# A change to a kernel

A Trainium2 kernel in raw Bass. Each change is traced through the code before it is run; then its result is given, and at the end why.

## The inputs

From the reference program:

~~~python
kernel_name = 'mk_adaln_d2_jaxref_r8_4572e6'
~~~

The reference program's inputs, by name, type and shape:

~~~text
L0_attn_x: float32 [2, 1024, 128]
L0_attn_W_r: float32 [128, 128]
L0_attn_b_r: float32 [128]
L0_attn_W_k: float32 [128, 128]
L0_attn_b_k: float32 [128]
L0_attn_W_v: float32 [128, 128]
L0_attn_b_v: float32 [128]
L0_attn_W_td: float32 [128, 128]
L0_attn_b_td: float32 [128]
L0_attn_global_decay: float32 [128]
L0_ffn_wqkv: float32 [2, 128, 1536]
L0_ffn_q_scale: float32 [2, 64]
L0_ffn_k_scale: float32 [2, 64]
L0_ffn_wo: float32 [2, 512, 128]
L0_ffn_ln_g: float32 [2, 128]
L0_ffn_ln_b: float32 [2, 128]
L0_ffn_w1: float32 [2, 128, 682]
L0_ffn_b1: float32 [2, 682]
L0_ffn_w2: float32 [2, 341, 128]
L0_ffn_b2: float32 [2, 128]
L0_c: float32 [2, 128]
L0_wmod: float32 [128, 768]
L1_attn_nu_log: float32 [64]
L1_attn_theta_log: float32 [64]
L1_attn_gamma_log: float32 [64]
L1_attn_B_re: float32 [64, 128]
L1_attn_B_im: float32 [64, 128]
L1_attn_C_re: float32 [128, 64]
L1_attn_C_im: float32 [128, 64]
L1_attn_D: float32 [128, 128]
L1_ffn_router_w: float32 [8, 128]
L1_ffn_router_bias: float32 [8]
L1_ffn_sw1: float32 [128, 256]
L1_ffn_sw3: float32 [128, 256]
L1_ffn_sw2: float32 [256, 128]
L1_ffn_ew1: float32 [8, 128, 128]
L1_ffn_ew2: float32 [8, 128, 128]
L1_c: float32 [2, 128]
L1_wmod: float32 [128, 768]
~~~

## The kernel

This version passes the check below. Parts that the changes do not touch are left out, as marked.

~~~python
from contextlib import ExitStack
import numpy as np
import concourse.bass as bass
from concourse import mybir
F32 = mybir.dt.float32
BF16 = mybir.dt.bfloat16
I32 = mybir.dt.int32
ALU = mybir.AluOpType
ACT = mybir.ActivationFunctionType
AX = mybir.AxisListType
P = 128
B, T = 2, 1024
NTOK = B * T
NT = NTOK // P
GW = 512
NG = NTOK // GW
GPB = NG // B
TPG = GW // P
LAYERS = 2
H, DH = 8, 64
W = 64
INNER = H * DH
# ... lines 23 to 25 left out
SEQ = 16
NCH = T // SEQ
PASSES = 4
EPS = 1e-5
# ... lines 30 to 36 left out
SA, CA, GA, SB, CB, GB = range(6)
class Steps:
    def __init__(self, eng, sem):
        self.eng, self.sem, self.base, self.n = eng, sem, 0, 0
    def did(self, ins):
        ins.then_inc(self.sem, 1)
        self.n += 1
    def sync(self):
        self.eng.wait_ge(self.sem, self.base + self.n)
    def one(self, ins):
        self.did(ins)
        self.sync()
    def enter(self, i, per):
        self.start, self.per = self.base + self.n, per
        self.base, self.n = self.start + i * per, 0
    def leave(self, times):
        assert self.n == self.per, (self.n, self.per)
        self.base, self.n = self.start + times * self.per, 0
def program(nc, a, out):
    with ExitStack() as ctx:
        def sb(name, shape, dt=F32):
            return ctx.enter_context(nc.sbuf_tensor(name, shape, dt))
# ... lines 59 to 68 left out
        wqkv = sb("wqkv", [P, 3 * INNER])
# ... lines 70 to 78 left out
        before = sb("before", [P, NE, NE])
# ... lines 80 to 82 left out
        half = sb("half", [P, 16])
        mod = sb("mod", [P, 2, 6, 2])
# ... lines 85 to 90 left out
        x_cm = sb("x_cm", [P, NTOK])
        z = sb("z", [P, NTOK])
        hsA = sb("hsA", [P, NTOK])
# ... lines 94 to 96 left out
        ek, gek, ekv, sab, sbb, _, rsg = (big[:, i, :] for i in range(7))
        oT = big[:, 0:4, :]
        hsM = big[:, 4, :]
        ew1 = big[:, 6, 0:NE * P].rearrange("p (e n) -> p e n", e=NE)
        ew2 = big[:, 6, NE * P:].rearrange("p (e n) -> p e n", e=NE)
        tcos = big[:, 5, T:]
# ... lines 103 to 112 stand in the diff
        rb = sb("rb", [P, 2 * INNER])
        qkn = sb("qkn", [P, 2 * INNER])
        ssq = sb("ssq", [P, 16])
# ... lines 116 to 123 left out
        ph = vAB[:, :, :, :].rearrange("p k u n -> p (k u n)").rearrange("p (j b c) -> p j b c", j=SEQ, b=B)
        cur = z[:, :].rearrange("p (j b c) -> p j b c", j=SEQ, b=B)
        sums = sb("sums", [P, 2, H])
        orc = sb("orc", [P, H])
        osb = sb("osb", [P, INNER])
        gel = sb("gel", [P, 2, GW])
        hg = sb("hg", [P, 3, GW])
        vst = sb("vst", [P, B, NCH])
        cend = sb("cend", [P, B, NCH])
# ... lines 133 to 138 stand in the diff
        psO = ps("psO", [P, 2, GW])
# ... lines 140 to 146 stand in the diff
            dve dve_b act_own pool_own fallback fallback_b rope_ready tabs_phase tabs_ready z_ready hsA_ready
            k_mm q_mm sq_k sq_q ssq_k ssq_q rope_k rope_q sum_k sum_q ssq_max rn_ready q_ready k_ready
            v_fill v_evac qT_fill qT_evac kT_fill kT_evac pT_fill pT_evac oT_fill oT_evac
            s_done negmax p_ready pv_done va_up0 va_up1 va_low0 va_low1 o_norm
# ... lines 151 to 156 left out
        def gsl(g):
            return slice(g * GW, (g + 1) * GW)
        def bof(g):
            return g // GPB
        def ln_no(stage, g):
            return stage * NG + g
# ... lines 163 to 187 left out
        def by_chunk(row, g):
            return row[:, gsl(g)].rearrange("p (c j) -> p c j", j=SEQ)
        def of_group(steps, g, first):
            at = first + g % GPB * (NCH // GPB)
            return steps[:, :, bof(g), at:at + NCH // GPB].rearrange("p j c -> p c j")
        def tile(i):
            return slice(i * P, (i + 1) * P)
        LEAD = 3
        def has(i):
            return 0 <= i < NT
# ... lines 198 to 219 left out
        def _(sp):
            xr = a["x"].rearrange("b t d -> (b t) d").rearrange("(n p) d -> p n d", p=P)
            for g in range(NG):
                sp.dma_start(xt[:, g * TPG:(g + 1) * TPG, :], xr[:, g * TPG:(g + 1) * TPG, :]).then_inc(s[f"ld_x{g}"], 16)
                if g == 0:
                    sp.dma_start(wmod[:, 0, :], a["wmod"][:, 0, :]).then_inc(s["ld_wm0"], 16)
            sp.dma_start(wrkv[:, :, :], a["wrkv"]).then_inc(s["ld_wr"], 16)
            sp.dma_start(identb[:, :], a["identb"]).then_inc(s["ld_wa"], 16)
            sp.dma_start(ropeb[:, :, :, :], a["rope"]).then_inc(s["ld_wa"], 16)
            sp.dma_start(masks[:, :, :, :], a["masks"]).then_inc(s["ld_wa"], 16)
            sp.dma_start(qks[:, :, :, :], a["qks"].to_broadcast([P, 2, 2, DH])).then_inc(s["ld_wa"], 16)
            sp.dma_start(wmod[:, 1, :], a["wmod"][:, 1, :]).then_inc(s["ld_wm1"], 16)
            sp.dma_start(tvec, a["tvec"].to_broadcast([P, T])).then_inc(s["ld_lru"], 16)
            sp.dma_start(wlru[:, :, :], a["wlru"]).then_inc(s["ld_lru"], 16)
            def v_halves(l, i):
                n, u = l * NT + i, i % 2
                sp.wait_ge(s["v_evac"], n + 1)
                sp.dma_start(vA[0:64, u, :], vB[0:64, u, :]).then_inc(s[f"va_low{u}"], 16)
                if has(i + 1):
# ... lines 239 to 244 stand in the diff
                sp.dma_start(wqkv[:, :], a["wqkv"][l]).then_inc(s["ld_wq"], 16)
                if l:
                    sp.wait_ge(s["z_ready"], NG * l)
                sp.dma_start(wo[:, :, :], a["wo"][l].rearrange("(c p) n -> p c n", p=P)).then_inc(s["ld_wl"], 16)
                sp.dma_start(w1[:, :], a["w1"][l]).then_inc(s["ld_wl"], 16)
                sp.dma_start(w2[:, 0:2, :], a["w2"][l, 0:256, :].rearrange("(c p) n -> p c n", p=P)).then_inc(s["ld_wl"], 16)
                sp.dma_start(w2[0:HID - 256, 2, :], a["w2"][l, 256:HID, :]).then_inc(s["ld_wl"], 16)
                if l == 0:
                    for dst, name in ((wsh[:, :, :], "wsh"), (wsh2[:, :, :], "wsh2"), (wrt[:, :], "wrt"),
                                      (before[:, :, :], "before")):
                        sp.dma_start(dst, a[name]).then_inc(s["ld_moe"], 16)
                    sp.dma_start(rbias[:, :], a["rbias"].to_broadcast([P, NE])).then_inc(s["ld_moe"], 16)
# ... lines 257 to 262 stand in the diff
            for g in range(NG):
                sp.wait_ge(s["out_ready"], TPG * (g + 1))
                sp.dma_start(outr[:, g * TPG:(g + 1) * TPG, :], big[:, 4, gsl(g)].rearrange("p (n d) -> p n d", n=TPG)).then_inc(s["st_out"], 16)
            sp.wait_ge(s["st_out"], 16 * NG)
        @block.scalar
        def _(act):
            act.dma_start(ident[:, :], a["ident"]).then_inc(s["ld_c"], 16)
            act.dma_start(vec[:, :], a["vec"]).then_inc(s["ld_c"], 16)
            own = Steps(act, s["act_own"])
            act.wait_ge(s["ld_c"], 32)
            act.activation(silc[:, :], vec[:, V_C:V_C + 4], ACT.Silu).then_inc(s["silu_c"], 1)
            def ln_norm(n, src=None):
                act.wait_ge(s["ln_rstd"], n + 1)
                if n >= 2:
# ... lines 277 to 284 stand in the diff
            def mixer_norm(g):
                ln_norm(ln_no(0, g), xt[:, g * TPG:(g + 1) * TPG, :])
            def mixer_x(g):
                act.wait_ge(s["xT_fill"], g + 1)
                act.activation(x_cm[:, gsl(g)], psT0[:, :], ACT.Copy).then_inc(s["xT_evac"], 1)
            def load_table(function):
                act.activation(sc[:, 9:10], half[:, 0:1], function).then_inc(s["table"], 1)
            def mixer_out(g):
                if g == 0:
                    act.wait_ge(s["mod_fin"], 1)
# ... lines 295 to 299 left out
            act.wait_ge(s["init"], 2)
            load_table(ACT.Exp)
            mixer_out(0)
            for g in range(NG):
                act.wait_ge(s["kv_mm"], 2 * g + 1)
                own.one(act.activation(ek[:, gsl(g)], psS[:, g % 2, :], ACT.Exp, bias=vec[:, V_BK:V_BK + 1]))
                if g == 0:
                    act.wait_ge(s["sc_ready"], 1)
                act.activation(ek[:, gsl(g)], ek[:, gsl(g)], ACT.Identity, bias=0.0, scale=sc[:, 1:2]).then_inc(s["ek_ready"], 1)
                act.wait_ge(s["ek_ready"], g + 1)
                act.activation(gek[:, gsl(g)], ek[:, gsl(g)], ACT.Identity, bias=sc[:, 3:4], scale=sc[:, 2:3]).then_inc(s["gek_ready"], 1)
# ... lines 311 to 315 left out
            for g in range(NG):
                act.wait_ge(s["r_mm"], g + 1)
                own.one(act.activation(rsg[:, gsl(g)], psQK[:, g % 2, :], ACT.Sigmoid, bias=vec[:, V_BR:V_BR + 1]))
                act.activation(rsg[:, gsl(g)], rsg[:, gsl(g)], ACT.Copy, scale=20.0).then_inc(s["r_ready"], 1)
            act.wait_ge(s["mod_mm"], 2)
            act.activation(modr[:, :], psO[:, 1, 0:12], ACT.Copy).then_inc(s["mod_raw"], 1)
            act.wait_ge(s["table"], 1)
            load_table(ACT.Exp)
            def squares_k(n):
                act.wait_ge(s["rope_k"], 2 * n + 2)
                if n:
                    act.wait_ge(s["ssq_k"], n)
                act.activation(sq[:, INNER:], psQK[:, 1, :], ACT.Square).then_inc(s["sq_k"], 1)
            def squares_q(n):
                act.wait_ge(s["rope_q"], 2 * n + 2)
                if n:
                    act.wait_ge(s["ssq_q"], n)
                act.activation(sq[:, 0:INNER], psQK[:, 0, :], ACT.Square).then_inc(s["sq_q"], 1)
# ... lines 334 to 345 stand in the diff
                act.wait_ge(s["v_fill"], n + 1)
                u = n % 2
                if n >= 2:
                    act.wait_ge(s[f"va_low{u}"], 16 * lows(n - 2))
                    act.wait_ge(s[f"va_up{u}"], 16 * ups(n - 2))
                elif n == 0:
                    act.wait_ge(s["x_mixed"], NG)
                act.activation(vB[:, u, :], psO[:, 1, :], ACT.Copy).then_inc(s["v_evac"], 1)
            def p_turned(n, hb):
                act.wait_ge(s["pT_fill"], 2 * n + hb + 1)
                act.activation(pT[:, 4 * hb:4 * hb + 4, :], four((psT0, psT1)[hb]), ACT.Copy).then_inc(s["pT_evac"], 1)
# ... lines 357 to 364 left out
            def o_turned(n):
                act.wait_ge(s["oT_fill"], n + 1)
                act.activation(oT[:, :, tile(n % NT)], four(psO[:, 0, :]), ACT.Copy).then_inc(s["oT_evac"], 1)
            def exps(n, hb):
                act.wait_ge(s["negmax"], 2 * n + hb + 1)
# ... lines 370 to 378 left out
            def attention(l, i):
                n = l * NT + i
                if has(i):
                    p_turned(n, 0)
                    p_turned(n, 1)
                if i == NT - 1:
                    ln_norm(ln_no(2 + l, 0))
                    mlp_ln_out(l, 0)
                    act.wait_ge(s["table"], GELU_AFTER[l])
# ... lines 388 to 406 stand in the diff
            def mlp_gelus(l, g):
                for j, (o, m) in enumerate(HCH):
                    if j == 1 and g + 1 < NG:
                        ln_norm(ln_no(2 + l, g + 1))
                    elif j and g == NG - 1 and l + 1 == LAYERS:
                        ln_norm(late_ln(0, j - 1))
# ... lines 413 to 417 left out
                    act.activation(gel[0:m, k % 2, :], psS[0:m, k % 2, :], ACT.Gelu, bias=vec[0:m, c:c + 1]).then_inc(s["gelu_done"], 1)
            for l in range(LAYERS):
                for i in range(-LEAD, NT):
                    attention(l, i)
                for g in range(NG):
# ... lines 423 to 426 left out
                    if l and g == 1:
                        act.wait_ge(s["tabs_phase"], 1)
                        act.activation(tcos, tcos, ACT.Sin, scale=TWO_PI).then_inc(s["tabs_ready"], 1)
                        act.activation(tsin[:, :], tsin[:, :], ACT.Sin, scale=sc[:, 8:9]).then_inc(s["tabs_ready"], 1)
                        act.wait_ge(s["table"], 5)
# ... lines 432 to 434 left out
                if l == 0:
                    act.wait_ge(s["table"], 3)
# ... lines 437 to 448 left out
            act.wait_ge(s["mod_fin"], 2)
# ... lines 450 to 462 left out
            act.activation(sq[:, 0:P], psQK[:, 1, 0:P], ACT.Sigmoid).then_inc(s["sig_done"], 1)
            for k in range(3, 2 * NG):
                shared_silu(k)
            act.wait_ge(s["table"], 6)
            load_table(ACT.Gelu)
            for g in range(NG):
                for e in range(NE):
# ... lines 470 to 475 left out
                    act.activation(gel[:, k % 2, :], psQK[:, k % 2, :], ACT.Gelu).then_inc(s["eh_act"], 1)
        @block.gpsimd
        def _(pool):
# ... lines 479 to 493 stand in the diff
                    src = ropeb[:, :, c, :]
                    scl = qks[:, l, c // 2, :]
                    if c % 2 == 0:
                        i = pool.tensor_tensor(dst, src, scl.unsqueeze(1).to_broadcast([P, 8, DH]), ALU.mult)
                    else:
                        r = scl.rearrange("p (a d) -> p a d", a=2)[:, ::-1, :]
                        i = pool.tensor_tensor(dst.rearrange("p n (a d) -> p n a d", a=2),
                                               src.rearrange("p n (a d) -> p n a d", a=2),
# ... lines 502 to 509 left out
            pool.tensor_scalar(sc[:, 3:4], sc[:, 1:2], 1e-6, 0.0, ALU.mult, ALU.add).then_inc(s["sc_ready"], 1)
# ... lines 511 to 519 left out
            def quotient(g):
                c = gsl(g)
                pool.wait_ge(s["rcp_ready"], g + 1)
                pool.tensor_tensor(ekv[:, c], ekv[:, c], gek[:, c], ALU.mult).then_inc(s["quot_ready"], 1)
            def current(g):
                pool.wait_ge(s["quot_ready"], g + 1)
                pool.wait_ge(s["r_ready"], g + 1)
                pool.tensor_tensor(of_group(cur, g, 0), by_chunk(ekv, g), by_chunk(rsg, g), ALU.mult).then_inc(s["cur_ready"], 1)
            for g in range(NG):
                pool.wait_ge(s["gek_ready"], g + 1)
                pool.wait_ge(s["sb_ready"], g + 1)
                pool.tensor_tensor(gek[:, gsl(g)], gek[:, gsl(g)], sbb[:, gsl(g)], ALU.add).then_inc(s["den_ready"], 1)
# ... lines 532 to 584 left out
                ts(wcs[:, 1, :], wlru[:, 3, :], c(11), 0.0, ALU.mult, ALU.add)
            pool.wait_ge(s["r_ready"], NG)
            pool.wait_ge(s["cur_ready"], NG - 1)
# ... lines 588 to 594 stand in the diff
            def rope_sum(n, part):
                r = slice(part * INNER, (part + 1) * INNER)
                o = (ra_q, ra_k)[part][n % 2]
                name = "qk"[part]
                pool.wait_ge(s["rope_" + name], 2 * n + 2)
                pool.tensor_tensor(o, o, rb[:, r], ALU.add).then_inc(s["sum_" + name], 1)
            def norms(n):
# ... lines 602 to 605 left out
                pool.tensor_tensor(rn[:, :], ssq[:, :], half[:, :], ALU.pow).then_inc(s["rn_ready"], 1)
            def k_normed(n):
# ... lines 608 to 611 left out
                pool.tensor_tensor(heads(qkn[:, INNER:]), heads(ra_k[n % 2]), rn[:, 8:16].unsqueeze(2).to_broadcast([P, H, DH]),
                                   ALU.mult).then_inc(s["k_ready"], 1)
            def attention(l, i):
                n = l * NT + i
                if has(i + 2):
# ... lines 617 to 624 stand in the diff
            for l in range(LAYERS):
                for i in range(-LEAD, NT):
                    attention(l, i)
# ... lines 628 to 630 left out
                ln_rstd(ln_no(2 + l, 0))
# ... lines 632 to 649 left out
            def lru_sine(g):
# ... lines 651 to 654 left out
                pool.tensor_tensor(lru_sin[g % 2], z[:, gsl(g)], tsin[:, t], ALU.mult).then_inc(s["lru_m2"], 1)
# ... lines 656 to 666 left out
            ln_rstd(late_ln(1, 2))
            ln_rstd(late_ln(1, 3))
            pool.wait_ge(s["pairs_ready"], 2)
            own.one(pool.tensor_tensor(big4, big4, before[:, :, :].unsqueeze(1).to_broadcast(sh4), ALU.mult))
            pool.tensor_tensor(big4, big4, big5, ALU.add).then_inc(s["better_ready"], 1)
        @block.vector
# ... lines 673 to 688 stand in the diff
                dve.wait_ge(s[f"ld_x{g}"], 16)
                ln_stats(ln_no(0, g), xt[:, g * TPG:(g + 1) * TPG, :])
            mixer_stats(0)
            mixer_stats(1)
            dve.wait_ge(s["ld_c"], 32)
            def modulation(k, bank):
                dve.wait_ge(s[("mod_mm", "mod_raw")[k]], 1)
# ... lines 696 to 703 left out
                dve.tensor_copy(zero[:, 0:1], mod[:, k, 0, 0:1]).then_inc(s["mod_fin"], 1)
            modulation(0, psQK[:, 0, :])
            def ln(n):
                dve.wait_ge(s["ln_t1"], n - NG + 1)
                ln_stats(n, stat_bank(n))
# ... lines 709 to 730 left out
            def at(j):
                return ph[:, j - 1, :, 1:NCH + 1] if j else ph[:, SEQ - 1, :, 0:NCH]
            both = [own, Steps(dve, s["dve_b"])]
            both[1].did(dve.memset(vst[:, 1, :], 0.0))
            def membrane_pass(steps):
                for j in range(SEQ):
                    for b in range(B):
                        steps[b].sync()
                        steps[b].did(dve.scalar_tensor_tensor(out=vst[:, b, :], in0=at(j)[:, b, :], scalar=-0.3,
                                                              in1=cur[:, j, b, :], op0=ALU.mult, op1=ALU.add))
                    for b in range(B):
                        steps[b].sync()
                        steps[b].did(dve.scalar_tensor_tensor(out=at(j + 1)[:, b, :], in0=at(j)[:, b, :], scalar=-1.0,
                                                              in1=vst[:, b, :], op0=ALU.is_lt, op1=ALU.subtract))
# ... lines 745 to 754 left out
            def checked_pass(steps):
                one = steps[0].one
                one(dve.tensor_copy(cend[:, :, :], at(0)))
                membrane_pass(steps)
                for st in steps:
                    st.sync()
                one(dve.tensor_tensor(cend[:, :, :], cend[:, :, :], at(0), ALU.not_equal))
                one(dve.tensor_reduce(cnt[:, 0:1], cend[:, :, :], AX.XY, ALU.add))
                one(dve.transpose(cntT[:, :], cnt[:, :]))
                for q in range(4):
                    steps[0].did(dve.tensor_reduce(cntf[0:1, q:q + 1], cntT[32 * q:32 * q + 1, :], AX.X, ALU.add))
                steps[0].sync()
# ... lines 767 to 774 stand in the diff
                changed = checked_pass(again)
                with dve.If(changed != 0):
                    with dve.Fori(0, NCH) as k:
                        for st in again:
                            st.enter(k, 2 * SEQ)
                        membrane_pass(again)
# ... lines 781 to 799 stand in the diff
                w = GW - (g % GPB == GPB - 1)
                dve.tensor_copy(dst[64:128, o + 1:o + 1 + w], src[64:128, o:o + w]).then_inc(s[name], 1)
            def heads(x):
                return x.rearrange("p (h d) -> p h d", h=H)
            def rope_products(n, part):
                name = "qk"[part]
                dve.wait_ge(s[name + "_mm"], n + 1)
                if n >= 2:
                    dve.wait_ge(s[name + "_ready"], n - 1)
                if n:
                    dve.wait_ge(s["sum_" + name], n)
                r = slice(part * INNER, (part + 1) * INNER)
                o = (ra_q, ra_k)[part][n % 2]
                at8 = n % (NT // B)
                dve.tensor_tensor(heads(o), heads(psQK[:, part, :]),
                                  rope[:, at8, 2 * part, :].unsqueeze(1).to_broadcast([P, H, DH]),
                                  ALU.mult).then_inc(s["rope_" + name], 1)
                dve.tensor_tensor(rb[:, r].rearrange("p (h a d) -> p h a d", h=H, a=2),
                                  psQK[:, part, :].rearrange("p (h a d) -> p h a d", h=H, a=2)[:, :, ::-1, :],
                                  rope[:, at8, 2 * part + 1, :].rearrange("p (a d) -> p a d", a=2).unsqueeze(1)
                                  .to_broadcast([P, H, 2, DH // 2]), ALU.mult).then_inc(s["rope_" + name], 1)
            def sum_squares(n, part):
                name = "qk"[part]
                dve.wait_ge(s["sq_" + name], n + 1)
                if n:
                    dve.wait_ge(s["rn_ready"], n)
                dve.tensor_reduce(ssq[:, 8 * part:8 * part + 8], heads(sq[:, part * INNER:(part + 1) * INNER]),
                                  AX.X, ALU.add).then_inc(s["ssq_" + name], 1)
# ... lines 828 to 831 left out
            def q_normed(n):
                dve.wait_ge(s["rn_ready"], n + 1)
                dve.wait_ge(s["sum_q"], n + 1)
                if n:
                    dve.wait_ge(s["qT_fill"], n)
                dve.tensor_tensor(heads(qkn[:, 0:INNER]), heads(ra_q[n % 2]), rn[:, 0:8].unsqueeze(2).to_broadcast([P, H, DH]),
                                  ALU.mult).then_inc(s["q_ready"], 1)
            def negmax(n, hb):
                dve.wait_ge(s["s_done"], 2 * n + hb + 1)
                dve.tensor_reduce(nmx[:, 4 * hb:4 * hb + 4], psS[:, hb, :].rearrange("p (h k) -> p h k", h=4),
                                  AX.X, ALU.max, negate=True).then_inc(s["negmax"], 1)
            def o_scaled(n):
                dve.wait_ge(s["pv_done"], n + 1)
                own.one(dve.reciprocal(orc[:, :], sums[:, n % 2, :]))
                if n:
                    dve.wait_ge(s["oT_fill"], n)
                dve.tensor_tensor(osb[:, :].rearrange("p (c e d) -> p c e d", c=4, e=2),
# ... lines 849 to 873 stand in the diff
                dve.tensor_tensor(z[:, gsl(g)], z[:, gsl(g)], psQK[:, 0, :], ALU.add).then_inc(s["zmid"], 1)
                dve.wait_ge(s["zmid"], n + 1)
                shifted(hsM, z, g, "hsM_ready")
            def residual(l, g):
                n = l * NG + g
                dve.wait_ge(s["w2_done"], n + 1)
                dve.scalar_tensor_tensor(out=z[:, gsl(g)], in0=w2_bank(l, g), scalar=vec[:, V_B2 + l:V_B2 + l + 1],
# ... lines 881 to 887 stand in the diff
                                             in1=x_cm[:, gsl(g)], op0=ALU.mult, op1=ALU.add).then_inc(s["x_mixed"], 1)
# ... lines 889 to 902 stand in the diff
                    mid(l, 0)
                if has(i):
                    o_scaled(n)
                if i >= NT - 2:
                    mid(l, i - NT + 3)
                if has(i + 3) and i > -LEAD:
                    sum_squares(n + 3, 1)
                    sum_squares(n + 3, 0)
# ... lines 911 to 920 stand in the diff
                def gated(g, j):
                    o, m = HCH[j]
                    n = l * NG + g
# ... lines 924 to 955 left out
            dve.wait_ge(s["x_mixed"], 2 * NG)
            dve.wait_ge(s["mod_fin"], 2)
            def lru_products(g):
# ... lines 959 to 967 left out
                dve.tensor_tensor(lru_half[g % 2], psO[:, 0, :], tsin[:, t], ALU.mult).then_inc(s["bu_half"], 1)
            def lru_scan(g):
# ... lines 970 to 972 left out
                dve.tensor_tensor_scan(z[:, gsl(g)], sc[:, 7:8].to_broadcast([P, GW]), lru_in[g % 2],
                                       0.0 if g % GPB == 0 else z[:, last:last + 1], ALU.mult, ALU.add).then_inc(s["lru_g"], 1)
# ... lines 975 to 1045 left out
            for g in range(NG):
# ... lines 1047 to 1064 left out
                i.then_inc(s["out_ready"], TPG)
        @block.tensor
        def _(pe):
            mm = pe.matmul
# ... lines 1069 to 1072 left out
            def ln_t1(n, src):
                if n > 2 * NG:
                    pe.wait_ge(s["ln_norm"], TPG * stat_before(n))
                four(stat_flat(n), lambda k: src[:, k * P:(k + 1) * P]).then_inc(s["ln_t1"], 1)
            def ln_t2(n):
                pe.wait_ge(s["ln_norm"], TPG * (n + 1))
                if n:
                    pe.wait_ge(s["ln_out"], out_before(n))
                four(out_bank(n), lambda k: lnx[:, n % 2, k, :]).then_inc(s["ln_t2"], 1)
            pe.wait_ge(s["ld_c"], 32)
            def mixer_turn(g):
# ... lines 1084 to 1086 left out
                four(psT0, lambda k: xt[:, g * TPG + k, :]).then_inc(s["xT_fill"], 1)
            def receptance(g):
                if g >= 2:
                    pe.wait_ge(s["r_ready"], g - 1)
                pe.wait_ge(s["mod_fin"], 1)
                mm(psQK[:, g % 2, :], wrkv[:, 0, :], hsA[:, gsl(g)], start=True, stop=True).then_inc(s["r_mm"], 1)
# ... lines 1093 to 1096 left out
            pe.wait_ge(s["silu_c"], 1)
            def modulation(k, bank):
# ... lines 1099 to 1102 left out
                i.then_inc(s["mod_mm"], 1)
# ... lines 1104 to 1108 left out
            for g in range(NG):
                pe.wait_ge(s["ln_out"], ln_no(0, g) + 1)
                if g >= 2:
                    pe.wait_ge(s["ek_ready"], g - 1)
                mm(psS[:, g % 2, :], wrkv[:, 1, :], hsA[:, gsl(g)], start=True, stop=True).then_inc(s["kv_mm"], 1)
                if g >= 2:
                    pe.wait_ge(s["num_ready"], g - 1)
                mm(psO[:, g % 2, :], wrkv[:, 2, :], hsA[:, gsl(g)], start=True, stop=True).then_inc(s["kv_mm"], 1)
                if g + 1 < NG:
                    mixer_turn(g + 1)
                    ln_t2(ln_no(0, g + 1))
            for g in range(NG):
# ... lines 1121 to 1170 stand in the diff
                    pe.wait_ge(s["pT_evac"], 2 * (n - 2) + 2)
                elif i == 1:
                    pe.wait_ge(s["kT_evac"], n)
                    pe.wait_ge(s["qT_evac"], n)
# ... lines 1175 to 1180 stand in the diff
                n = l * NT + i
                for hb in range(2):
                    pe.wait_ge(s["p_ready"], 8 * n + 4 * hb + 4)
                    pe.wait_ge(s[("qT_evac", "kT_evac")[hb]], min(n + 2, (l + 1) * NT))
                    four((psT0, psT1)[hb], lambda k: prob[:, 4 * hb + k, :]).then_inc(s["pT_fill"], 1)
# ... lines 1186 to 1209 left out
            def weigh_v(l, i):
# ... lines 1211 to 1217 left out
                if l and i == 0:
                    pe.wait_ge(s["z_ready"], NG * l)
                elif i == 0:
                    pe.wait_ge(s["ln_out"], ln_no(1, NG - 1) + 1)
# ... lines 1222 to 1226 left out
            def turn_o(l, i):
                n = l * NT + i
                pe.wait_ge(s["o_norm"], n + 1)
                four(psO[:, 0, :], lambda k: osb[:, k * P:(k + 1) * P]).then_inc(s["oT_fill"], 1)
            def out_proj(l, g):
                if g:
                    pe.wait_ge(s["zmid"], l * NG + g)
                for c in range(4):
                    i = mm(psQK[:, 0, :], wo[:, c, :], oT[:, c, gsl(g)], start=(c == 0), stop=(c == 3))
                i.then_inc(s["wo_done"], 1)
            def turn(l, g):
                pe.wait_ge(s["hsM_ready"], 2 * (l * NG + g + 1))
                ln_t1(ln_no(2 + l, g), hsM[:, gsl(g)])
# ... lines 1240 to 1246 stand in the diff
                    pe.wait_ge(s["rope_q"], 2 * NT * (l + 1))
                    pe.wait_ge(s["sq_q"], NT * (l + 1))
                    out_proj(l, 0)
# ... lines 1250 to 1253 left out
                if has(i):
                    turn_p(l, i)
                if has(i + 1):
# ... lines 1257 to 1271 stand in the diff
                if i == NT - 1:
                    ln_t2(ln_no(2 + l, 0))
                if i >= NT - 2:
                    out_proj(l, i - NT + 3)
                if has(i):
                    turn_o(l, i)
            def late_t1(kind, g):
                if kind == 0:
                    pe.wait_ge(s["x_mixed"], NG + g + 1)
# ... lines 1281 to 1283 left out
            for l in range(LAYERS):
                n = l * NT
                if l:
                    pe.wait_ge(s["ln_out"], ln_no(1 + l, NG - 1) + 1)
                    pe.wait_ge(s["gelu_done"], 3 * NG * l)
                    pe.wait_ge(s["hg_done"], 3 * NG * l)
                    pe.wait_ge(s["z_ready"], NG * l - 1)
# ... lines 1291 to 1294 left out
                for g in range(NG):
                    n = l * NG + g
                    if g == NG - 1 and l + 1 < LAYERS:
                        pe.wait_ge(s["ld_wq"], 16 * (l + 2))
                        pe.wait_ge(s["zmid"], n + 1)
                        pe.wait_ge(s["z_ready"], n - 1)
                        proj_qk(l + 1, 0)
                    pe.wait_ge(s["ln_out"], ln_no(2 + l, g) + 1)
                    for j, (o, m) in enumerate(HCH):
# ... lines 1304 to 1311 left out
                        mm(psO[0:m, k % 2, :], w1[:, o:o + m], hn[:, g % 2, :], start=True, stop=True).then_inc(s["a_mm"], 1)
# ... lines 1313 to 1316 left out
                    if n:
                        pe.wait_ge(s["z_ready"], n)
                    if g == NG - 2 and l + 1 < LAYERS:
                        pe.wait_ge(s["ln_norm"], TPG * (ln_no(2 + l, NG - 1) + 1))
# ... lines 1321 to 1474 left out
    before = np.broadcast_to((np.arange(NE)[None, :] < np.arange(NE)[:, None]).astype(np.float32), (P, NE, NE))
# ... lines 1476 to 1526 left out
~~~

## The check

Each version is built for the chip and then run in the instruction-level simulator with its race detector on. The run must end, and the outputs must be finite and agree with the reference within bounds. A version can fail by a data race, a semaphore race, a deadlock, NaN or inf, wrong values, a read of memory that it has not written, or a refusal by the build. The simulator fills memory that was never written with NaN and refuses most reads of bytes that still belong to an earlier tile.

## Change 1, to the kernel above

~~~diff
--- before.py
+++ after.py
@@ -103,10 +103,10 @@
         tsin = sb("tsin", [P, T])
         lnx = sb("lnx", [P, 2, TPG, P])
         st6 = sb("st6", [P, TPG, 6])
-        mv = sb("mv", [P, 2, TPG, 2])
-        nmean = sb("nmean", [P, 2, TPG])
-        nmr = sb("nmr", [P, 2, TPG])
-        rst = sb("rst", [P, 2, TPG])
+        mv = sb("mv", [P, 4, TPG, 2])
+        nmean = sb("nmean", [P, 4, TPG])
+        nmr = sb("nmr", [P, 4, TPG])
+        rst = sb("rst", [P, 4, TPG])
         hn = sb("hn", [P, 2, GW])
         sq = sb("sq", [P, 2 * INNER])
         ra = sb("ra", [P, 4 * INNER])
@@ -133,6 +133,7 @@
         cnt = sb("cnt", [P, 32])
         cntT = sb("cntT", [P, 32])
         cnti = sb("cnti", [1, 8], I32)
+        ones = sb("ones", [P, 1])
         cntf = sb("cntf", [1, 8])
         psQK = ps("psQK", [P, 2, GW])
         psS = ps("psS", [P, 2, GW])
@@ -140,7 +141,7 @@
         psT0 = ps("psT0", [P, GW])
         psT1 = ps("psT1", [P, GW])
         names = """ld_x0 ld_x1 ld_x2 ld_x3 ld_wm0 ld_wm1 ld_ew ld_c ld_wr ld_wa ld_wq ld_wl ld_lru ld_moe ld_out st_out
-            init table edges mod_raw silu_c mod_mm mod_fin sc_ready
+            init table edges mod_raw cnt_ready cnt_sum renewed spk hsA_dma1 hsA_dma2 hsA_dma3 silu_c mod_mm mod_fin sc_ready
             ln_t1 ln_var ln_rstd ln_norm ln_t2 ln_out
             xT_fill xT_evac
             kv_mm num_ready ek_ready gek_ready ekv_ready sb_ready den_ready r_mm r_ready rcp_ready quot_ready cur_ready x_mixed
@@ -239,6 +240,14 @@
                     if n:
                         sp.wait_ge(s["pv_done"], n)
                     sp.dma_start(vA[64:128, 1 - u, :], vB[64:128, u, :]).then_inc(s[f"va_up{u}"], 16)
+            def stack_in(l, g):
+                if l == 0:
+                    sp.wait_ge(s["ln_out"], ln_no(1, g) + 1)
+                else:
+                    sp.wait_ge(s["z_ready"], g + 1)
+                o, w = g * GW, GW - (g % GPB == GPB - 1)
+                sp.dma_start(hsA[0:64, o:o + GW], z[0:64, o:o + GW]).then_inc(s[f"hsA_dma{g}"], 16)
+                sp.dma_start(hsA[64:128, o + 1:o + 1 + w], z[64:128, o:o + w]).then_inc(s[f"hsA_dma{g}"], 16)
             for l in range(LAYERS):
                 if l:
                     sp.wait_ge(s["v_fill"], NT * l)
@@ -257,6 +266,8 @@
                     sp.wait_ge(s["x_mixed"], NG)
                     sp.dma_start(ew1, a["ew1"]).then_inc(s["ld_ew"], 16)
                     sp.dma_start(ew2, a["ew2"]).then_inc(s["ld_ew"], 16)
+                for g in ((1, 2, 3) if l == 0 else (3,)):
+                    stack_in(l, g)
                 for i in range(NT):
                     v_halves(l, i)
             outr = out.rearrange("b t d -> (b t) d").rearrange("(n p) d -> p n d", p=P)
@@ -277,8 +288,8 @@
                     act.wait_ge(s["ln_t2"], n - 1)
                 src = stat_bank(n) if src is None else src
                 for k in range(TPG):
-                    act.activation(lnx[:, n % 2, k, :], src[:, k, :], ACT.Identity, bias=nmr[:, n % 2, k:k + 1],
-                                   scale=rst[:, n % 2, k:k + 1]).then_inc(s["ln_norm"], 1)
+                    act.activation(lnx[:, n % 2, k, :], src[:, k, :], ACT.Identity, bias=nmr[:, n % 4, k:k + 1],
+                                   scale=rst[:, n % 4, k:k + 1]).then_inc(s["ln_norm"], 1)
             def ln_out(n, dst, scale, bias):
                 act.wait_ge(s["ln_t2"], n + 1)
                 act.activation(dst, out_bank(n), ACT.Identity, bias=bias, scale=scale).then_inc(s["ln_out"], 1)
@@ -334,12 +345,14 @@
             def stack_out(g):
                 b = bof(g)
                 ln_out(ln_no(1, g), z[:, gsl(g)], mod[:, 0, CB, b:b + 1], mod[:, 0, SB, b:b + 1])
-            for g in range(NG - 1):
-                ln_norm(ln_no(1, g))
-                stack_out(g)
-                if g == 1:
-                    squares_k(0)
-                    squares_q(0)
+            ln_norm(ln_no(1, 0))
+            stack_out(0)
+            ln_norm(ln_no(1, 1))
+            ln_norm(ln_no(1, 2))
+            stack_out(1)
+            squares_k(0)
+            squares_q(0)
+            ln_norm(ln_no(1, 3))
             def four(bank):
                 return bank.rearrange("p (c t) -> p c t", c=4)
             def v_copy(n):
@@ -388,19 +401,23 @@
                     load_table(ACT.Gelu)
                 if n == 2 - LEAD:
                     stack_out(NG - 1)
-                    v_copy(0)
                 if has(i + 3) and i > -LEAD:
                     squares_k(n + 3)
-                    squares_q(n + 3)
+                    if n == 1 - LEAD:
+                        stack_out(NG - 2)
+                    if i != 2 - LEAD:
+                        squares_q(n + 3)
+                if n == 1 - LEAD:
+                    v_copy(0)
                 if has(i + 1):
                     exps(n + 1, 0)
                     exps(n + 1, 1)
+                if i == 2 - LEAD:
+                    squares_q(n + 3)
                 if has(i + 2):
                     q_turned(n + 2)
                     k_turned(n + 2)
-                    if n == 1 - LEAD:
-                        ln_norm(ln_no(1, NG - 1))
-                    else:
+                    if n != 1 - LEAD:
                         v_copy(n + 2)
                 if has(i):
                     o_turned(n)
@@ -479,15 +496,16 @@
             own = Steps(pool, s["pool_own"])
             pool.memset(half[:, :], -0.5).then_inc(s["init"], 1)
             pool.memset(kT2[:, :, :, :], 0.0).then_inc(s["init"], 1)
-            pool.wait_ge(s["init"], 2)
+            pool.memset(ones[:, :], 1.0).then_inc(s["init"], 1)
+            pool.wait_ge(s["init"], 3)
             def copy(dst, src):
                 return pool.tensor_scalar(dst, src, 1.0, 0.0, ALU.mult, ALU.add)
             def ln_rstd(n):
                 pool.wait_ge(s["ln_var"], n + 1)
-                if n >= 2:
-                    pool.wait_ge(s["ln_norm"], TPG * (n - 1))
-                own.one(pool.tensor_tensor(rst[:, n % 2, :], mv[:, n % 2, :, 1], half[:, 0:TPG], ALU.pow))
-                pool.tensor_tensor(nmr[:, n % 2, :], nmean[:, n % 2, :], rst[:, n % 2, :], ALU.mult).then_inc(s["ln_rstd"], 1)
+                if n >= 4:
+                    pool.wait_ge(s["ln_norm"], TPG * (n - 3))
+                own.one(pool.tensor_tensor(rst[:, n % 4, :], mv[:, n % 4, :, 1], half[:, 0:TPG], ALU.pow))
+                pool.tensor_tensor(nmr[:, n % 4, :], nmean[:, n % 4, :], rst[:, n % 4, :], ALU.mult).then_inc(s["ln_rstd"], 1)
             def rope_tables(l):
                 for c in range(4):
                     dst = rope[:, :, c, :]
@@ -588,7 +606,18 @@
             for k, edge in enumerate((hsA[64:128, T:T + 1], hsA[64:128, 0:1], hsM[64:128, T:T + 1], hsM[64:128, 0:1])):
                 pool.memset(edge, 0.0).then_inc(s["edges"], 1)
                 pool.wait_ge(s["edges"], k + 1)
-            for g in range(NG - 1):
+            pool.wait_ge(s["cnt_ready"], 1)
+            for g in (2, 3):
+                pool.tensor_scalar(by_chunk(ekv, g), of_group(ph, g, 1), -1.0, mod[:, 0, GA, bof(g):bof(g) + 1],
+                                   ALU.is_lt, ALU.mult).then_inc(s["spk"], 1)
+            def add_spikes(g):
+                pool.wait_ge(s["spk"], g - 1)
+                pool.wait_ge(s["x_mixed"], g)
+                pool.tensor_tensor(x_cm[:, gsl(g)], x_cm[:, gsl(g)], ekv[:, gsl(g)], ALU.add).then_inc(s["x_mixed"], 1)
+            add_spikes(2)
+            ln_rstd(ln_no(1, 0))
+            add_spikes(3)
+            for g in range(1, NG):
                 ln_rstd(ln_no(1, g))
             def heads(x):
                 return x.rearrange("p (h d) -> p h d", h=H)
@@ -617,8 +646,6 @@
                     norms(n + 2)
                     pool.wait_ge(s["q_ready"], n + 3)
                     k_normed(n + 2)
-                if n == 1 - LEAD:
-                    ln_rstd(ln_no(1, NG - 1))
                 if has(i + 3):
                     rope_sum(n + 3, 1)
                     rope_sum(n + 3, 0)
@@ -673,16 +700,16 @@
         def _(dve):
             own = Steps(dve, s["dve"])
             def ln_stats(n, src):
-                if n >= 2:
-                    dve.wait_ge(s["ln_norm"], TPG * (n - 1))
+                if n >= 4:
+                    dve.wait_ge(s["ln_norm"], TPG * (n - 3))
                 for k in range(TPG):
                     own.did(dve.bn_stats(st6[:, k, :], src[:, k, :]))
                 own.sync()
                 for k in range(TPG):
-                    own.did(dve.bn_aggr(mv[:, n % 2, k, :], st6[:, k, :]))
+                    own.did(dve.bn_aggr(mv[:, n % 4, k, :], st6[:, k, :]))
                 own.sync()
-                own.did(dve.tensor_scalar(nmean[:, n % 2, :], mv[:, n % 2, :, 0], -1.0, None, ALU.mult))
-                dve.tensor_scalar(mv[:, n % 2, :, 1], mv[:, n % 2, :, 1], EPS, None, ALU.add).then_inc(s["ln_var"], 1)
+                own.did(dve.tensor_scalar(nmean[:, n % 4, :], mv[:, n % 4, :, 0], -1.0, None, ALU.mult))
+                dve.tensor_scalar(mv[:, n % 4, :, 1], mv[:, n % 4, :, 1], EPS, None, ALU.add).then_inc(s["ln_var"], 1)
             own.one(dve.memset(ph[:, :, :, :], 0.0))
             own.one(dve.memset(cnt[:, :], 0.0))
             def mixer_stats(g):
@@ -767,8 +794,24 @@
                 one(dve.tensor_reduce(cntf[0:1, 4:5], cntf[0:1, 0:4], AX.X, ALU.add))
                 one(dve.tensor_copy(cnti[0:1, 0:1], cntf[0:1, 4:5]))
                 return dve.value_load(cnti[0:1, 0:1], min_val=0, max_val=P * B * NCH)
-            changed = checked_pass(both)
+            own.one(dve.tensor_copy(cend[:, :, :], at(0)))
+            membrane_pass(both)
+            for st in both:
+                st.sync()
+            own.one(dve.tensor_tensor(cend[:, :, :], cend[:, :, :], at(0), ALU.not_equal))
+            dve.tensor_reduce(cnt[:, 0:1], cend[:, :, :], AX.XY, ALU.add).then_inc(s["cnt_ready"], 1)
+            def threshold(steps, g):
+                steps.did(dve.tensor_scalar(by_chunk(ekv, g), of_group(ph, g, 1), -1.0, mod[:, 0, GA, bof(g):bof(g) + 1],
+                                            ALU.is_lt, ALU.mult))
+            threshold(own, 0)
+            dve.wait_ge(s["cnt_sum"], 1)
+            own.one(dve.tensor_copy(cnti[0:1, 0:1], psT1[0:1, 0:1]))
+            threshold(own, 1)
+            changed = dve.value_load(cnti[0:1, 0:1], min_val=0, max_val=P * B * NCH)
             with dve.If(changed != 0):
+                dve.wait_ge(s["cnt_ready"], 1)
+                dve.wait_ge(s["spk"], 2)
+                own.sync()
                 again = [Steps(dve, s["fallback"]), Steps(dve, s["fallback_b"])]
                 for b in range(B):
                     again[b].did(dve.memset(vst[:, b, :], 0.0))
@@ -781,19 +824,18 @@
                     for st in again:
                         st.leave(NCH)
                         st.sync()
+                renewed = Steps(dve, s["renewed"])
+                for g in range(NG):
+                    threshold(renewed, g)
+                renewed.sync()
             def add_spikes(g):
-                b = bof(g)
-                own.one(dve.tensor_scalar(by_chunk(ekv, g), of_group(ph, g, 1), -1.0, mod[:, 0, GA, b:b + 1],
-                                          ALU.is_lt, ALU.mult))
                 dve.wait_ge(s["xT_evac"], g + 1)
                 dve.tensor_tensor(x_cm[:, gsl(g)], x_cm[:, gsl(g)], ekv[:, gsl(g)], ALU.add).then_inc(s["x_mixed"], 1)
+            own.sync()
             add_spikes(0)
             add_spikes(1)
-            ln(ln_no(1, 0))
-            add_spikes(2)
-            ln(ln_no(1, 1))
-            add_spikes(3)
-            dve.wait_ge(s["x_mixed"], NG)
+            for g in range(NG):
+                ln(ln_no(1, g))
             def shifted(dst, src, g, name):
                 o = g * GW
                 dve.tensor_copy(dst[0:64, o:o + GW], src[0:64, o:o + GW]).then_inc(s[name], 1)
@@ -849,25 +891,19 @@
                                   psO[:, 0, :].rearrange("p (c e d) -> p c e d", c=4, e=2),
                                   orc[:, :].rearrange("p (e c) -> p c e", e=2).unsqueeze(3).to_broadcast([P, 4, 2, DH]),
                                   ALU.mult).then_inc(s["o_norm"], 1)
-            def stack_in(g):
-                dve.wait_ge(s["ln_out"], ln_no(1, g) + 1)
-                shifted(hsA, z, g, "hsA_ready")
             def qk_first(n):
                 rope_products(n, 1)
                 rope_products(n, 0)
-                if n == 0:
-                    stack_in(1)
                 sum_squares(n, 1)
                 sum_squares(n, 0)
                 clamped(n)
-            stack_in(0)
-            ln(ln_no(1, 2))
+            dve.wait_ge(s["ln_out"], ln_no(1, 0) + 1)
+            shifted(hsA, z, 0, "hsA_ready")
             dve.wait_ge(s["rope_ready"], 4)
             qk_first(0)
-            ln(ln_no(1, 3))
             rope_products(1, 1)
+            rope_products(1, 0)
             q_normed(0)
-            rope_products(1, 0)
             def mid(l, g):
                 n = l * NG + g
                 dve.wait_ge(s["wo_done"], n + 1)
@@ -881,7 +917,8 @@
                                          in1=z[:, gsl(g)], op0=ALU.add, op1=ALU.add).then_inc(s["z_ready"], 1)
                 dve.wait_ge(s["z_ready"], n + 1)
                 if l + 1 < LAYERS:
-                    shifted(hsA, z, g, "hsA_ready")
+                    if g < NG - 1:
+                        shifted(hsA, z, g, "hsA_ready")
                 else:
                     b = bof(g)
                     dve.scalar_tensor_tensor(out=x_cm[:, gsl(g)], in0=z[:, gsl(g)], scalar=mod[:, 0, GB, b:b + 1],
@@ -889,14 +926,23 @@
             def attention(l, i):
                 n = l * NT + i
                 early = i == 1 - LEAD
-                if has(i + 3) and i > -LEAD and not early:
+                if i == 2 - LEAD:
+                    rope_products(n + 3, 1)
+                    negmax(n + 1, 0)
+                    negmax(n + 1, 1)
+                    if l:
+                        q_normed(n + 2)
+                    rope_products(n + 3, 0)
+                    if l == 0:
+                        q_normed(n + 2)
+                elif has(i + 3) and i > -LEAD and not early:
                     rope_products(n + 3, 1)
                     rope_products(n + 3, 0)
-                if has(i + 2) and not early:
+                if has(i + 2) and i > 2 - LEAD:
                     q_normed(n + 2)
                 if i == NT - 2:
                     ln(ln_no(2 + l, 0))
-                if has(i + 1):
+                if has(i + 1) and i > 2 - LEAD:
                     negmax(n + 1, 0)
                     negmax(n + 1, 1)
                 if i == NT - 3:
@@ -911,10 +957,6 @@
                     clamped(n + 3)
                 if early and l:
                     residual(l - 1, NG - 1)
-                elif early:
-                    stack_in(2)
-                elif n == 2 - LEAD:
-                    stack_in(3)
             for l in range(LAYERS):
                 for i in range(-LEAD, NT):
                     attention(l, i)
@@ -1121,50 +1163,64 @@
                 receptance(g)
             pe.wait_ge(s["num_ready"], NG)
             modulation(1, psO[:, 1, :])
+            def stacked(l, i):
+                g = i // TPG
+                if l == 0 and g or g == NG - 1:
+                    pe.wait_ge(s[f"hsA_dma{g}"], 32 * (l + 1))
+                else:
+                    pe.wait_ge(s["hsA_ready"], 2 * (l + g + 1))
+            def proj_part(l, i, part):
+                n = l * NT + i
+                name = "qk"[part]
+                stacked(l, i)
+                if n:
+                    pe.wait_ge(s["rope_" + name], 2 * n)
+                    pe.wait_ge(s["sq_" + name], n)
+                mm(psQK[:, part, :], hsA[:, tile(i)], wqkv[:, part * INNER:(part + 1) * INNER], start=True,
+                   stop=True).then_inc(s[name + "_mm"], 1)
             def proj_qk(l, i):
-                n = l * NT + i
-                pe.wait_ge(s["hsA_ready"], 2 * (l * NG + i // TPG + 1))
-                for part in (1, 0):
-                    name = "qk"[part]
-                    if n:
-                        pe.wait_ge(s["rope_" + name], 2 * n)
-                        pe.wait_ge(s["sq_" + name], n)
-                    mm(psQK[:, part, :], hsA[:, tile(i)], wqkv[:, part * INNER:(part + 1) * INNER], start=True,
-                       stop=True).then_inc(s[name + "_mm"], 1)
+                proj_part(l, i, 1)
+                proj_part(l, i, 0)
             def keep_clock(times, bank):
                 for _ in range(times):
                     mm(bank, identb[:, :], masks[:, 1, 0, :].unsqueeze(1).to_broadcast([P, 4, P]), start=True, stop=True)
             pe.wait_ge(s["xT_evac"], NG)
             pe.wait_ge(s["r_ready"], NG)
             pe.wait_ge(s["ld_wa"], 64)
-            pe.wait_ge(s["dve_b"], 1 + 2 * SEQ * (PASSES - 1) + SEQ + 8)
+            pe.wait_ge(s["dve_b"], 1 + 2 * SEQ * (PASSES - 1) + SEQ)
             keep_clock(12, psO[:, 0, :])
+            pe.wait_ge(s["init"], 3)
+            pe.wait_ge(s["cnt_ready"], 1)
+            mm(psT1[0:1, 0:1], cnt[:, 0:1], ones[:, :], start=True, stop=True).then_inc(s["cnt_sum"], 1)
+            keep_clock(10, psO[:, 0, :])
             def stack_t1(g):
                 pe.wait_ge(s["x_mixed"], g + 1)
                 four(stat_flat(ln_no(1, g)), lambda k: x_cm[:, g * GW + k * P:g * GW + (k + 1) * P]).then_inc(s["ln_t1"], 1)
             stack_t1(0)
             stack_t1(1)
+            keep_clock(2, psT1[:, :])
+            stack_t1(2)
+            keep_clock(8, psT1[:, :])
+            stack_t1(3)
+            ln_t2(ln_no(1, 0))
             keep_clock(4, psT1[:, :])
-            stack_t1(2)
-            keep_clock(2, psT1[:, :])
-            ln_t2(ln_no(1, 0))
-            stack_t1(3)
             pe.wait_ge(s["ld_wq"], 16)
             pe.wait_ge(s["edges"], 4)
-            proj_qk(0, 0)
+            proj_part(0, 0, 1)
             ln_t2(ln_no(1, 1))
+            proj_part(0, 0, 0)
+            ln_t2(ln_no(1, 2))
             proj_qk(0, 1)
-            ln_t2(ln_no(1, 2))
             keep_clock(4, psT1[:, :])
             def proj_v(l, i):
                 n = l * NT + i
-                pe.wait_ge(s["hsA_ready"], 2 * (l * NG + i // TPG + 1))
+                stacked(l, i)
                 if n:
                     pe.wait_ge(s["v_evac"], n)
                 else:
                     pe.wait_ge(s["ln_norm"], TPG * (ln_no(1, NG - 1) + 1))
                 mm(psO[:, 1, :], hsA[:, tile(i)], wqkv[:, 2 * INNER:3 * INNER], start=True, stop=True).then_inc(s["v_fill"], 1)
-            def turn_qk(l, i):
+            def turn_qk(l, i, between=None):
                 n = l * NT + i
                 pe.wait_ge(s["q_ready"], n + 1)
                 if i >= 2:
@@ -1175,6 +1231,8 @@
                 elif n == 0:
                     pe.wait_ge(s["ln_norm"], TPG * (ln_no(1, 2) + 1))
                 four(psT0, lambda k: qkn[:, k * P:(k + 1) * P]).then_inc(s["qT_fill"], 1)
+                if between is not None:
+                    between()
                 pe.wait_ge(s["k_ready"], n + 1)
                 four(psT1, lambda k: qkn[:, INNER + k * P:INNER + (k + 1) * P]).then_inc(s["kT_fill"], 1)
             def turn_p(l, i):
@@ -1240,7 +1298,7 @@
             def attention(l, i):
                 n = l * NT + i
                 early = i == 1 - LEAD
-                if has(i + 3) and i > -LEAD and not early:
+                if has(i + 3) and i > -LEAD and not early and n != 2 - LEAD:
                     proj_qk(l, i + 3)
                 if i == NT - 3:
                     pe.wait_ge(s["ld_wl"], 16 * 4 * (l + 1))
@@ -1257,15 +1315,14 @@
                     scores(l, i + 1)
                 if has(i):
                     weigh_v(l, i)
-                if n == 2 - LEAD:
+                if n == 1 - LEAD:
+                    proj_v(0, 0)
+                    proj_part(0, 2, 1)
+                    turn_qk(0, 0, lambda: proj_part(0, 2, 0))
                     ln_t2(ln_no(1, NG - 1))
-                    proj_v(0, 0)
-                    turn_qk(0, 1)
-                    proj_v(0, 1)
                 elif early:
                     turn_qk(l, 0)
-                    if l:
-                        proj_v(l, 0)
+                    proj_v(l, 0)
                 elif has(i + 2):
                     proj_v(l, i + 2)
                     turn_qk(l, i + 2)
~~~

### Trace

1. The diff, in order.
- mv, nmean, nmr, rst go from 2 to 4 slots; `ones` [128,1] is added. Seven semaphores: cnt_ready, cnt_sum, renewed, spk, hsA_dma1..3.
- SP gets `stack_in`: z to hsA, groups 1..3 for layer 0, group 3 for layer 1.
- ACT: LN slots become n % 4; the order of norms, stack_outs, squares and v_copy(0) changes.
- Pool: memset of `ones`; `ln_rstd` waits for n-4; spikes and adds for groups 2, 3; rstd moves.
- DVE: the last pass is open-coded, the count comes through psT1, threshold(0/1), `renewed`, a new attention order, stack_in removed.
- PE: proj_part, stacked, count matmul, order of t1, t2 and turns.

2. LN slots. Slot n % 4 was last used by n-4, whose normalisation ends at ln_norm = 4(n-3). Both `dve.wait_ge(s["ln_norm"], TPG * (n - 3))` and the Pool wait ask for exactly that. For n=7 it is 16, supplied by the four mixer norms. lnx stays at two slots, and ACT still waits ln_t2 >= n-1 before reuse. Closed.

3. The count. DVE's reduce into cnt increments cnt_ready. PE waits init >= 3 (`ones`) and cnt_ready >= 1, then writes psT1[0:1,0:1] with K=128, M=N=1, a legal output in one bank. DVE waits cnt_sum, copies to cnti with `own.one`, then loads the register. Can a later psT1 write meet that read? The next is `keep_clock(2, psT1[:, :])`, after stack_t1(1) with x_mixed >= 2; DVE raises that after the copy. The lowered dve_b target is 1+96+16 = 113, below the 129 that the four passes give.

4. ACT still waits init >= 2 although three increments now exist. All are Pool's, in queue order, with half and kT2 first; each core takes its shares in order, so the third cannot complete before the second. No other engine adds to init.

5. Spikes. DVE writes ekv groups 0, 1; Pool writes 2, 3 after cnt_ready, so ph is final and cur has been consumed, unless the fallback is taken. x_mixed is raised by two engines: DVE gives 1, 2; Pool waits `x_mixed` >= 2, gives 3, waits 3, gives 4. No two increments are concurrent. Is x_cm group 2 evacuated for Pool? Pool waited r_ready NG, and PE waits xT_evac NG and r_ready NG before t1; the ACT sigmoids come after the mixer loop on the FIFO engine. The printed part does not place each mixer_x(g), but the r loop follows the mixer's loop.

6. Fallback: DVE waits spk >= 2 and own.sync before rewriting ekv, while Pool's reads of ekv wait for x_mixed >= 2, raised after the If. cnt is rewritten only after cnt_sum was waited. `renewed` reads ph after the passes have synced. vB cannot overwrite ph, since v_copy(0) waits x_mixed NG.

7. Start-up cycle? PE: t1(0), t1(1); DVE ln(4) gives ln_var 5; Pool adds group 2, does rstd(4), adds group 3, so t1(2), t1(3) proceed. ACT norm 4; PE ln_t2(4); ACT stack_out(0), norm 5, norm 6 (ln_t2 >= 5 is met). DVE shifts group 0, hsA_ready = 2; PE proj_part(0,0,1), ln_t2(5), q part, ln_t2(6), for which stack_out(1) precedes squares_k(0) on ACT. proj_qk(0,1) needs sq_k, sq_q = 1, raised by squares(0). ACT then does norm 7.

8. Layer 0, i=-2. PE: proj_v(0,0) waits ln_norm 32 (norm 7 is issued). proj_part(0,2,1) needs rope_k 4 and sq_k 2: DVE rope_products(1,1) before the loop, ACT squares_k(1). turn_qk(0,0) needs q_ready 1; q_normed(0) needs rn_ready 1 from Pool norms(0). The inner proj_part(0,2,0) needs sq_q 2: ACT stack_out(2) needs ln_t2 7, already issued, then squares_q(1). ln_t2(7) follows with stack_out(2) done. ACT v_copy(0), q_turned(0), k_turned(0) find their fills.

9. i=-1. DVE rope(2,1) needs k_mm 3, k_ready 1, sum_k 2, all from i=-2. negmax(0) needs scores(0), which PE issues before turn_qk(0,1); ACT's exps(0) then run, and squares_q(2) follows rope(2,0), which needs only q_mm 3, q_ready 1, sum_q 2. q_normed(1) needs rn_ready 2 (ssq 2 from i=-2). PE turn_qk(0,1) gets q_ready 2. i=0: proj_qk(0,3) needs rope 6, sq 3: met. Layer 1, i=-1: rope(18,1), negmax(16), q_normed(17), rope(18,0); PE's proj_qk(1,2) asks rope_q 34+2 = 36 after rope(17,0), so nothing loops back. No cycle found.

10. hsA. Group 0 shift fills columns 1..512; DMA group 1 fills 513..1023, group 2 fills 1025..1536, group 3 fills 1537..2047; edges 0 and 1024 are Pool's. hsA_ready: 2 in layer 0, then 4, 6, 8 from residuals 0..2; stacked(1, ·) asks 2(1+g+1) = 4, 6, 8. Each hsA_dma takes two DMAs of 16, and PE waits 32, or 64 for group 3 in layer 1. The Trainium skill's DMA page says that only the full count means all data landed, and the full count is asked. Tile 4's shifted column 512 comes from group 0, already waited on.

11. Could mid overwrite z under an SP read? `dve.wait_ge(s["wo_done"], n + 1)` comes after PE projected every tile, thus after its DMA waits. Overwriting hsA group 3 in layer 1: SP waited `v_fill` >= NT, after PE's last layer-0 projection. SP's layer-1 z_ready 4 comes from DVE's early residual(0,3), which waits on nothing SP does later.

12. Banks. proj_v's ln_norm guard points to psO[:,1] as (1,3)'s statistics, and turn_qk's to psT0 for (1,2); weigh_v's ln_out guard points to psO[:,0] for output. psT1 thus appears free for keep_clock. The bank functions are left out. Growth in SBUF is under 200 bytes a partition; the total cannot be formed.

13. Forecast: no fault was found. The riskiest access is PE's read of hsA filled by DMA, closed by `pe.wait_ge(s[f"hsA_dma{g}"], 32 * (l + 1))`; next is the shared x_mixed, closed by `pool.wait_ge(s["x_mixed"], g)`. The version is expected to pass; the remaining doubt is in unprinted lines.

Verdict before the run: it passes the check (chance of passing: 77 in 100).

### Result

The version failed with a data race.

~~~text
PsumBankConflict: PSUM bank conflict (core 0): PE WRITE(psO) and the earlier Activation READ(psO) both use PSUM bank 5, partitions 0-31, and nothing orders them: the earlier instruction is Activation instruction #49 and engine PE is only synchronized with Activation instructions through #48.
Prior Instruction I-318 : ACT Activation wait:S[mod_mm]>=2 out=[dt.float32@modr_set:[[12, 128], [1, 12]]] in=[dt.float32@psO_set+512:[[1024, 128], [1, 12]], 0, 1, 0] func=ActivationFunctionType.Copy  update:S[mod_raw]++1
Current Instruction I-5438 :  PE Matmult wait:S[x_mixed]>=4 out=[dt.float32@psO_set+512:[[1024, 128], [1, 128]]] in=[dt.float32@ident_set:[[128, 128], [1, 128]], dt.float32@x_cm_set+1536:[[2048, 128], [1, 128]]] start_tensor_calc=True stop_tensor_calc=True is_transpose=True tile_size=(128, 128) tile_position=(0, 0) 
~~~

## Trying a fix

PE's transposes of x_cm group 3, waiting x_mixed >= 4, write psO+512, the bank that Activation instruction #49 reads into modr; PE knows Activation only through #48. `pe.wait_ge(s["r_ready"], NG)` covers ACT up to the last scaling of rsg; the modr copy follows it and raises only mod_raw, which no printed PE line waits for. Before the change, `ln_t2(ln_no(1, 0))` stood ahead of `stack_t1(3)`: its wait ln_norm >= 20 asked for a normalisation that ACT runs after the copy. The change moved `stack_t1(3)` ahead of it, and x_mixed 4 now comes from Pool. PE needs the copy's completion before this write. A mod_raw wait supplies exactly that and keeps the new order. The first three groups' transposes do not use this bank, and proj_v(0, 0) has its ln_norm wait.

~~~diff
--- before.py
+++ after.py
@@ -1202,4 +1202,5 @@
             stack_t1(2)
             keep_clock(8, psT1[:, :])
+            pe.wait_ge(s["mod_raw"], 1)
             stack_t1(3)
             ln_t2(ln_no(1, 0))
~~~

The copy raises mod_raw once on completion, so the wait orders PE after #49 before bank 5 is rewritten. ACT's copy needs only r_mm and mod_mm 2, which PE issued earlier, so no cycle arises. No space is added. The remaining risk is a second fault behind this one in the reordered start, above all in ln_t2's left-out output banks; the waits that can be read there hold. Chance of passing: 77 in 100.

The patched version passed the check.

The run confirms that `pe.wait_ge(s["mod_raw"], 1)` closes the race, in the simulator only, since the patched version was not run on a chip. It cures the fault with the one completion that PE lacked. The change's order stays; given up is only the freedom to start group 3's transposes before the modr copy ends. That the first three groups avoid this bank rests partly on left-out bank functions.

## Why change 1 failed

The deciding rule is the checker's: two engines on one PSUM bank and the same 32-partition quadrant need an order, even at disjoint columns. Here the columns also coincide: the first transpose writes columns 0 to 127 of `psO[:, 1, :]` and the copy reads columns 0 to 11, so without an order `modr` could also take transposed values of `x_cm`. The Trainium skill's PSUM page says that a TensorE write meeting a ScalarE read in one bank and quadrant raises a collision and mostly gives the reader wrong data.

Whether the two would meet on a chip was not tried; membrane passes and clock matmuls lie between, so overlap looks unlikely, but they order nothing between the copy and the write.

The trace in hindsight. Step 12 stopped short. It placed "(1,3)'s statistics" in `psO[:,1]`, correctly, then asked only whether psT1 was free for `keep_clock`. It never listed who had last read `psO[:, 1, :]`, although ACT's copy into `modr` is printed. Step 7 took `stack_t1(3)` ahead of `ln_t2` and tested that order for a cycle only; the `ln_norm` wait that used to precede this write was not entered as lost.

The printed code pointed to it: PE's last printed waits on ACT's own semaphores before `stack_t1(3)` are `xT_evac` and `r_ready`. What ordering DVE or Pool might pass on through `x_mixed` also needed tracing. The only printed DVE wait on `mod_raw` is inside `modulation`, whose one printed call, `modulation(0, psQK[:, 0, :])`, waits on `mod_mm` instead; where DVE calls it with k = 1 is not printed.

Step 13 therefore ranked the riskiest access wrongly. Step 11 says too much: at `i == NT - 3` PE issues `out_proj(l, 0)` before `proj_v(l, i + 2)`, so the first `wo_done` comes before tile 15's V projection; the q and k projections of that tile have passed the DMA waits by then, so its conclusion stands. The recounted figures of steps 2, 3, 9 and 10 (16, 113, 129, 36, the hsA columns) hold, and the patched version, which leaves the lines behind them as they were, passed.

To carry over. When a change moves a PSUM write ahead of another call on the same engine, list the waits inside that call and check whether one of them was the only order between the write and another engine's last access, read or write, to the same bank and quadrant.
